# A change to a kernel

A Trainium2 kernel in raw Bass. Each change is traced through the code before it is run; then its result is given, and at the end why.

## The inputs

The reference program's inputs, by name, type and shape:

~~~text
L0_attn_x: float32 [1, 2048, 128]
L0_attn_W_disp: float32 [128, 256]
L0_attn_W_val: float32 [128, 128]
L0_attn_rel_pos_emb: float32 [64, 16]
L0_attn_W_strain: float32 [16, 16]
L0_attn_W_pos: float32 [16, 16]
L0_attn_W_bond: float32 [16, 1]
L0_attn_W_dmg: float32 [16, 16]
L0_attn_b_dmg: float32 [16]
L0_attn_W_dmg_out: float32 [16, 1]
L0_attn_b_dmg_out: float32 [1]
L0_attn_W_cproj: float32 [128, 128]
L0_ffn_m1: float32 [128, 64]
L0_ffn_m2: float32 [64, 8, 64]
L0_ffn_mb: float32 [8, 64]
L0_ffn_w1: float32 [128, 8, 64]
L0_ffn_w2: float32 [64, 8, 128]
L0_ffn_b2: float32 [128]
L1_attn_in_proj_w: float32 [512, 128]
L1_attn_out_proj_w: float32 [128, 256]
L1_attn_conv_w_f: float32 [256, 4]
L1_attn_conv_b_f: float32 [256]
L1_attn_x_proj_w_f: float32 [40, 256]
L1_attn_dt_proj_w_f: float32 [256, 8]
L1_attn_dt_proj_b_f: float32 [256]
L1_attn_A_log_f: float32 [256, 16]
L1_attn_D_f: float32 [256]
L1_attn_conv_w_r: float32 [256, 4]
L1_attn_conv_b_r: float32 [256]
L1_attn_x_proj_w_r: float32 [40, 256]
L1_attn_dt_proj_w_r: float32 [256, 8]
L1_attn_dt_proj_b_r: float32 [256]
L1_attn_A_log_r: float32 [256, 16]
L1_attn_D_r: float32 [256]
L1_ffn_Wg: float32 [128, 128]
L1_ffn_bg: float32 [128]
L1_ffn_We: float32 [8, 128, 128]
L1_ffn_be: float32 [8, 128]
L2_attn_in_proj_w: float32 [384, 128]
L2_attn_in_proj_b: float32 [384]
L2_attn_out_proj_w: float32 [128, 128]
L2_attn_out_proj_b: float32 [128]
L2_attn_Qp_w: float32 [64, 128]
L2_attn_Qp_b: float32 [64]
L2_attn_Kp_w: float32 [64, 128]
L2_attn_Kp_b: float32 [64]
L2_attn_Vp_w: float32 [128, 128]
L2_attn_Vp_b: float32 [128]
L2_attn_lam: float32 []
L2_attn_ff1_w: float32 [512, 128]
L2_attn_ff1_b: float32 [512]
L2_attn_ff2_w: float32 [128, 512]
L2_attn_ff2_b: float32 [128]
L2_attn_ln1_g: float32 [128]
L2_attn_ln1_b: float32 [128]
L2_attn_ln2_g: float32 [128]
L2_attn_ln2_b: float32 [128]
L2_ffn_w1_w: float32 [512, 128]
L2_ffn_w1_s: float32 [512]
L2_ffn_w2_w: float32 [512, 128]
L2_ffn_w2_s: float32 [512]
L2_ffn_h1_w: float32 [512, 512]
L2_ffn_h1_s: float32 [512]
L2_ffn_h2_w: float32 [512, 512]
L2_ffn_h2_s: float32 [512]
L2_ffn_w3_w: float32 [128, 512]
L2_ffn_w3_s: float32 [128]
L3_attn_w_qkv: float32 [384, 128]
L3_attn_w_o: float32 [128, 128]
L3_ffn_w_gate: int32 [384, 128]
L3_ffn_w_up: int32 [384, 128]
L3_ffn_w_down: int32 [128, 384]
~~~

## The kernel

This version passes the check below. Parts that the changes do not touch are left out, as marked.

~~~python
from contextlib import ExitStack
import concourse.bass as bass
from concourse import mybir
P = 128
T = 2048
TB = T // P
C = 128
CH = 512
NCH = T // CH
F32 = mybir.dt.float32
BF16 = mybir.dt.bfloat16
I32 = mybir.dt.int32
# ... lines 13 to 32 left out
    def sb(self, name, shape, dt=F32):
        return self.ctx.enter_context(self.nc.sbuf_tensor(f"{self.tag}_{name}", shape, dt))
# ... lines 35 to 62 left out
def layernorm_transpose(nc, g, tag, load=None, src=None, affine=None, natural=None, transposed=True):
    src = g.X if src is None else src
    with ExitStack() as ctx:
# ... lines 66 to 74 left out
        norm_ready, tr_ready, ht_ready = r.sem("norm_ready"), r.sem("tr_ready"), r.sem("ht_ready")
        scale_ready, norm_act = r.sem("scale_ready"), r.sem("norm_act_ready")
        nm = r.sb("minus_mean", [P, TB])
        loads = r.sem("weights_loaded")
        with nc.Block() as block:
            @block.sync
            def _(sp):
                if load is not None:
                    n = load(sp, loads)
                    sp.wait_ge(loads, 16 * n)
            @block.vector
            def _(dve):
                step = Steps(dve, steps)
                for b in range(TB):
                    last = dve.bn_stats(st[:, b, :], src[:, b, :])
                step(last)
                for b in range(TB):
                    last = dve.bn_aggr(mv[:, b, :], st[:, b, :])
                step(last)
                step(dve.tensor_scalar(ve[:, :], mv[:, :, 1], 1.0e-5, None, ALU.add))
                dve.nop().then_inc(var_ready, 1)
                dve.wait_ge(std_ready, 1)
                step(dve.reciprocal(rs[:, :], sd[:, :]))
                step(dve.tensor_tensor(tmp[:, :], rs[:, :], rs[:, :], ALU.mult))
                step(dve.tensor_tensor(tmp[:, :], tmp[:, :], ve[:, :], ALU.mult))
                step(dve.tensor_scalar(tmp[:, :], tmp[:, :], -0.5, 1.5, ALU.mult, ALU.add))
                step(dve.tensor_tensor(rs[:, :], rs[:, :], tmp[:, :], ALU.mult))
                dve.scalar_tensor_tensor(nm[:, :], mv[:, :, 0], -1.0, rs[:, :], ALU.mult, ALU.mult).then_inc(scale_ready, 1)
                plain = affine is None
                for b in range(0, TB, 2):
                    ins = dve.tensor_scalar(xn[:, b, :], src[:, b, :], mv[:, b, 0:1], rs[:, b:b + 1], ALU.subtract, ALU.mult)
                    if plain:
                        ins.then_inc(norm_ready, 1)
                if not plain:
                    step(ins)
                    dve.wait_ge(norm_act, TB // 2)
                    step(dve.tensor_tensor(xn[:, :, :], xn[:, :, :], affine[0].unsqueeze(1).broadcast_to([P, TB, C]), ALU.mult))
                    dve.tensor_tensor(xn[:, :, :], xn[:, :, :], affine[1].unsqueeze(1).broadcast_to([P, TB, C]), ALU.add).then_inc(norm_ready, TB // 2)
                for q in range(1, NCH if transposed else 1, 2):
                    dve.wait_ge(tr_ready, q + 1)
                    dve.tensor_copy(g.hT[:, q * CH:(q + 1) * CH], g.ps[:, q * CH:(q + 1) * CH]).then_inc(ht_ready, 1)
            @block.scalar
            def _(act):
                act.wait_ge(var_ready, 1)
                act.activation(sd[:, :], ve[:, :], ACT.Sqrt).then_inc(std_ready, 1)
                act.wait_ge(scale_ready, 1)
                for b in range(1, TB, 2):
                    act.activation(xn[:, b, :], src[:, b, :], ACT.Identity, bias=nm[:, b:b + 1], scale=rs[:, b:b + 1]).then_inc(norm_act, 1)
                for q in range(0, NCH if transposed else 0, 2):
                    act.wait_ge(tr_ready, q + 1)
                    act.copy(g.hT[:, q * CH:(q + 1) * CH], g.ps[:, q * CH:(q + 1) * CH]).then_inc(ht_ready, 1)
            @block.tensor
            def _(pe):
                for b in range(TB if transposed else 0):
                    pe.wait_ge(norm_ready if b % 2 == 0 or affine is not None else norm_act, b // 2 + 1 if affine is None else TB // 2)
                    last = pe.transpose(g.ps[:, b * P:(b + 1) * P], xn[:, b, :], g.ident[:, :])
                    if b % 4 == 3:
                        last.then_inc(tr_ready, 1)
def bond_attention(nc, g, I):
    NH, HS, BD, W = 16, 8, 16, 64
    HH = P // BD
    PAD = W
    UB = 2 * W
    NPH = 2 * NCH
    GPP = W // 16
    TPG = 8
    TPP = GPP * TPG
    NT = NPH * TPP
    ND, NP_, NBT = 4, 4, 4
    ON_DVE = ((4, 5, 6, 7), (3, 4, 5, 6, 7))
    RING = (4, 5, 6)
    VB = 7
    with ExitStack() as ctx:
        r = Room(nc, ctx, "l0a")
        A = r.sb("A", [P, 2, 2, PAD + T])
        atb = r.sb("a_of_t", [P, 2, CH])
        wbs = r.sb("reducers", [P, 2, 4, 32])
        wc4 = r.sb("wcomb", [C, 2, 2, P])
        wv = r.sb("wv", [C, C])
        wc = r.sb("wc", [C, C])
# ... lines 155 to 160 stand in the diff
        band = nc.dram_tensor("l0a_band", [2, 4, P, UB * HH], F32, kind="Internal").ap()
        band_zeroed = r.sem("band_zeroed")
        with ExitStack() as ctx2:
            r2 = Room(nc, ctx2, "l0w")
            wd = r2.sb("wd", [C, 2 * P])
            wdT = r2.sb("wdT", [P, 2, C])
            wrep = r2.sb("wrep", [P, 2, BD])
            wblk = r2.sb("wblk", [P, 2, P])
            wpos = r2.sb("wpos", [BD, BD])
            wposr = r2.sb("wposr", [BD, HH, BD])
            relT = r2.sb("relT", [BD, W])
            wo = r2.sb("wo", [P, 2])
            bm = r2.sb("bm", [P, HH])
            bdo = r2.sb("bdo", [P, 1])
            def load(sp, s):
                n = 0
                def ld(dst, src):
                    nonlocal n
                    n += 1
                    sp.dma_start(dst, src, allow_slow_non_contiguous=True).then_inc(s, 16)
                ld(wd[:, :], I["L0_attn_W_disp"])
                ld(wv[:, :], I["L0_attn_W_val"])
                ld(wc[:, :], I["L0_attn_W_cproj"])
                ld(wpos[:, :], I["L0_attn_W_pos"])
                ld(relT[:, :], I["L0_attn_rel_pos_embT"])
                def each_head(dst, src):
                    ld(dst, src.unsqueeze(0).broadcast_to([HH, *src.shape]))
                each_head(wrep[:, 0, :], I["L0_attn_W_dmg"])
                each_head(wrep[:, 1, :], I["L0_attn_W_strain"])
                each_head(wo[:, 0:1], I["L0_attn_W_dmg_out"])
                each_head(wo[:, 1:2], I["L0_attn_W_bond"])
                each_head(bd[:, :], I["L0_attn_b_dmg"].rearrange("(a b) -> a b", b=1))
                ld(bdo[:, :], I["L0_attn_b_dmg_out"].rearrange("(a b) -> a b", b=1).broadcast_to([P, 1]))
                return n
            sel, zr = r2.sem("mask_steps"), r2.sem("zeroed")
            with nc.Block() as block:
                @block.vector
                def _(dve):
                    dve.memset(zero[:, :], 0.0).then_inc(zr, 1)
                    dve.memset(wbs[:, :, :, :], 0.0)
                    dve.memset(A[:, :, :, 0:PAD], 0.0)
                    dve.memset(V[:, :, :, HS:HS + 1], 1.0)
                    dve.memset(VS[:, :, :, HS:HS + 1], 1.0)
                    dve.memset(VS[0:W, 0, :, 0:HS], 0.0)
                @block.gpsimd
                def _(pool):
                    pool.memset(bm[:, :], 1.0).then_inc(sel, 1)
                    pool.wait_ge(sel, 1)
                    pool.affine_select(out=bm[:, :], in_=bm[:, :], compare_op=ALU.is_ge, fill=0.0, base=0,
                                       pattern=[[-BD, HH]], channel_multiplier=1).then_inc(sel, 1)
                    pool.wait_ge(sel, 2)
                    pool.affine_select(out=bm[:, :], in_=bm[:, :], compare_op=ALU.is_ge, fill=0.0, base=BD - 1,
                                       pattern=[[BD, HH]], channel_multiplier=-1)
                @block.sync
                def _(sp):
                    sp.wait_ge(zr, 1)
                    for par in range(2):
                        for b in range(4):
                            sp.dma_start(band[par, b], zero[:, :]).then_inc(band_zeroed, 16)
            layernorm_transpose(nc, g, "ln0", load)
            built, tr_ps, tr_sb = r2.sem("blocks_built"), r2.sem("wd_transposed"), r2.sem("wdT_copied")
            comb, comb_sb, pos_ps = r2.sem("weights_combined"), r2.sem("weights_copied"), r2.sem("pos_in_psum")
            with nc.Block() as block:
                @block.tensor
                def _(pe):
                    for hf in range(2):
                        mm = pe.transpose(g.ps[:, hf * P:(hf + 1) * P], wd[:, hf * P:(hf + 1) * P], g.ident[:, :])
                    mm.then_inc(tr_ps, 1)
                    pe.wait_ge(built, 1)
                    pe.matmul(g.ps[:, 2 * CH:2 * CH + W], wposr[:, :, :].rearrange("k h c -> k (h c)"), relT[:, :],
                              start=True, stop=True).then_inc(pos_ps, 1)
                    pe.wait_ge(tr_sb, 1)
                    for hf in range(2):
                        for k in range(2):
                            n = 2 * hf + k
                            mm = pe.matmul(g.ps[:, CH + n * P:CH + (n + 1) * P], wdT[:, hf, :], wblk[:, k, :], start=True, stop=True)
                    mm.then_inc(comb, 1)
                @block.vector
                def _(dve):
                    for k in range(2):
                        dve.tensor_tensor(wblk[:, k, :].rearrange("p (h c) -> p h c", c=BD),
                                          wrep[:, k, :].unsqueeze(1).broadcast_to([P, HH, BD]),
                                          bm[:, :].unsqueeze(2).broadcast_to([P, HH, BD]), ALU.mult)
                    dve.tensor_copy(wposr[:, :, :], wpos[:, :].unsqueeze(1).broadcast_to([BD, HH, BD])).then_inc(built, 1)
                    dve.wait_ge(tr_ps, 1)
                    dve.tensor_copy(wdT[:, :, :].rearrange("p h c -> p (h c)"), g.ps[:, 0:2 * P]).then_inc(tr_sb, 1)
                    for k in range(2):
# ... lines 248 to 253 stand in the diff
                    dve.tensor_copy(wc4[:, :, :, :].rearrange("c a b m -> c (a b m)"), g.ps[:, CH:2 * CH])
        dd = r.sb("diff_dve", [P, ND, 4, CH])
        dp = r.sb("diff_pool", [P, NP_, 4, CH])
        th = r.sb("tanh", [P, 2, CH])
        L = r.sb("logits", [P, 2 * GPP, CH])
        E = r.sb("exps", [P, 4, W, HH])
        mx = r.sb("maxima", [P, 4, HH])
        bn = r.sb("band_rows", [P, 4, UB, HH])
        bt = r.sb("band_transposed", [P, NBT, 4, P])
        O = r.sb("o", [P, 4, C])
        OT = r.sb("oT", [C, CH])
        rs = r.sb("inverse_sums", [P, 4, HH])
        diff_dve, diff_pool = r.sem("diff_dve"), r.sem("diff_pool")
        gelu_done, reduced = r.sem("gelu_done"), r.sem("reduced")
        tanh_done, logit_done = r.sem("tanh_done"), r.sem("logit_done")
        at_ready, atb_ready = r.sem("a_of_t_in_psum"), r.sem("a_of_t_in_sbuf")
        filled, emptied = r.sem("ring_filled"), r.sem("ring_emptied")
        maxd, expd = r.sem("max_done"), r.sem("exp_done")
        raw, masked = r.sem("first_block_copied"), r.sem("first_block_masked")
        written, loaded = r.sem("band_written"), [r.sem("band_loaded%d" % b) for b in range(4)]
        v_ps, inv, o_done = r.sem("values_in_psum"), r.sem("sums_inverted"), r.sem("o_done")
        ot_ps, ot_sb, y_ps, x_done = r.sem("oT_in_psum"), r.sem("oT_copied"), r.sem("y_in_psum"), r.sem("x_added")
        AQ, LB, BU = 4, 4, 8
        uses = {}
        def use(*key):
            return uses.setdefault(key, len(uses))
        def bank(n):
            return g.ps[:, n * CH:(n + 1) * CH]
        on_dve = [s for s in range(NT) if s % TPG in ON_DVE[s // TPG % 2]]
        on_pool = [s for s in range(NT) if s % TPG not in ON_DVE[s // TPG % 2]]
        turn_dve = {s: i for i, s in enumerate(on_dve)}
        turn_pool = {s: i for i, s in enumerate(on_pool)}
        assert GPP % 2 == 0
        def slot(s):
            if s in turn_dve:
                return dd[:, turn_dve[s] % ND, :, :], diff_dve, turn_dve[s]
            return dp[:, turn_pool[s] % NP_, :, :], diff_pool, turn_pool[s]
        def place(s):
            p, rest = divmod(s, TPP)
            dg, rest = divmod(rest, TPG)
            k, n = divmod(rest, 4)
            return p, p // 2, p % 2, dg, k, n
        def window(s):
            p, q, hf, dg, k, n = place(s)
            first = A[:, hf, k, q * CH + 16 * dg + n + 1:q * CH + 16 * dg + n + 2]
            return bass.AP(first.tensor, first.offset, [list(first.ap[0]), [4, 4], [1, CH]])
        with nc.Block() as block:
            @block.tensor
            def _(pe):
                def claim(*key):
                    u = use(*key)
                    if u >= len(RING):
                        pe.wait_ge(emptied, u - len(RING) + 1)
                    return bank(RING[u % len(RING)])
                def a_rows(q, hf, k):
                    out = claim("a", q, hf, k)
                    pe.matmul(out, wc4[:, hf, k, :], g.hT[:, q * CH:(q + 1) * CH], start=True, stop=True).then_inc(filled, 1)
                def values_rows(q, shifted):
                    out = claim("v", q, shifted)
                    for b in range(4):
                        t0 = (4 * q + b) * P - (W if shifted else 0)
                        o = out[:, b * P:(b + 1) * P]
                        if t0 < 0:
                            mm = pe.matmul(o[W:P, :], g.hT[:, 0:W], wv[:, :], start=True, stop=True)
                        else:
                            mm = pe.matmul(o, g.hT[:, t0:t0 + P], wv[:, :], start=True, stop=True)
                    mm.then_inc(filled, 1)
                def logits_transpose(p, b):
                    out = claim("l", p, b)
                    pe.wait_ge(logit_done, GPP * (p + 1))
                    for dg in range(GPP):
                        mm = pe.transpose(out[:, dg * P:(dg + 1) * P], L[:, p % 2 * GPP + dg, b * P:(b + 1) * P], g.ident[:, :])
                    mm.then_inc(filled, 1)
                def band_transpose(p, i):
                    b, hq = divmod(i, 2)
                    out = claim("b", p, i)
                    pe.wait_ge(loaded[b], 16 * (p + 1))
                    for h in range(4):
                        mm = pe.transpose(out[:, h * P:(h + 1) * P], bn[:, b, :, 4 * hq + h], g.ident[:, :])
                    mm.then_inc(filled, 1)
                def values(p, i):
                    q, hf = divmod(p, 2)
                    b, hq = divmod(i, 2)
                    pe.wait_ge(emptied, use("b", p, i) + 1)
                    if i == 0 and p > 0:
                        pe.wait_ge(o_done, p)
                        if hf == 0:
                            pe.wait_ge(x_done, q)
                    for h in range(4):
                        col = (b * HH + 4 * hq + h) * (HS + 1)
                        for s in range(2):
                            v = VS if s == 0 else V
                            mm = pe.matmul(g.ps[s * W:(s + 1) * W, VB * CH + col:VB * CH + col + HS + 1],
                                           bt[:, i % NBT, h, s * W:(s + 1) * W], v[:, 4 * q + b, hf * HH + 4 * hq + h, :],
                                           start=True, stop=True)
                    mm.then_inc(v_ps, 1)
                def o_transpose(q):
                    pe.wait_ge(o_done, 2 * q + 2)
                    for b in range(4):
                        mm = pe.transpose(g.ps[:, VB * CH + b * P:VB * CH + (b + 1) * P], O[:, b, :], g.ident[:, :])
                    mm.then_inc(ot_ps, 1)
                def project(q):
                    pe.wait_ge(ot_sb, q + 1)
                    for b in range(4):
                        mm = pe.matmul(g.ps[:, VB * CH + b * P:VB * CH + (b + 1) * P], OT[:, b * P:(b + 1) * P], wc[:, :],
                                       start=True, stop=True)
                    mm.then_inc(y_ps, 1)
                def tail(w, off):
                    q, hf = divmod(w, 2)
                    if w >= 2 and off < 4:
                        band_transpose(w - 2, 4 + off)
                    if w >= 2 and 1 <= off <= 8:
                        values(w - 2, off - 1)
                    if 1 <= w <= NPH and 5 <= off <= 8:
                        logits_transpose(w - 1, off - 5)
                    if w >= 2 and off == 14 and hf == 1:
                        o_transpose(q - 1)
                    if w < NPH and off == 15 and hf == 1 and q + 1 < NCH:
                        for n in range(AQ):
                            a_rows(q + 1, n // 2, n % 2)
                    if w < NPH and off == 17 and hf == 0:
                        values_rows(q, 0)
                        values_rows(q, 1)
                    if w >= 2 and off == 20 and hf == 1:
                        project(q - 1)
                    if 1 <= w <= NPH and off >= 28:
                        band_transpose(w - 1, off - 28)
                for n in range(AQ):
                    a_rows(0, n // 2, n % 2)
                for s in range(NT):
                    p, q, hf, dg, k, n = place(s)
                    ge, _, _ = slot(s)
                    pe.wait_ge(gelu_done, s + 1)
                    if n == 0 and s >= TPG:
                        pe.wait_ge(tanh_done if k == 0 else logit_done, s // TPG)
                    for c in range(4):
                        mm = pe.matmul(g.ps[32 * c:32 * c + 32, (2 + k) * CH:(3 + k) * CH], wbs[:, k, n, :], ge[:, c, :],
                                       start=(n == 0), stop=(n == 3))
                    mm.then_inc(reduced, 1)
                    tail(p, s % TPP)
                for w in range(NPH, NPH + 2):
                    for off in range(TPP):
                        tail(w, off)
            @block.vector
            def _(dve):
                def a_copy(q, hf, k):
                    u = use("a", q, hf, k)
                    dve.wait_ge(filled, u + 1)
                    dve.tensor_copy(A[:, hf, k, PAD + q * CH:PAD + (q + 1) * CH], bank(RING[u % len(RING)])).then_inc(emptied, 1)
                def values_copy(q, shifted):
                    u = use("v", q, shifted)
                    dve.wait_ge(filled, u + 1)
                    src = bank(RING[u % len(RING)]).rearrange("p (b h e) -> p b h e", b=4, e=HS)
                    if shifted and q == 0:
                        dve.tensor_copy(VS[:, 1:4, :, 0:HS], src[:, 1:4, :, :])
                        dve.tensor_copy(VS[W:P, 0, :, 0:HS], src[W:P, 0, :, :]).then_inc(emptied, 1)
                    else:
                        dve.tensor_copy((VS if shifted else V)[:, 4 * q:4 * q + 4, :, 0:HS], src).then_inc(emptied, 1)
                def a_of_t(p):
                    q, hf = divmod(p, 2)
                    at = slice(PAD + q * CH, PAD + (q + 1) * CH)
                    if p:
# ... lines 416 to 428 stand in the diff
                        dve.wait_ge(filled, use("l", p - 2, LB - 1) + 1)
                    dve.wait_ge(tanh_done, gi + 1)
                    dve.wait_ge(reduced, TPG * (gi + 1))
                    dve.scalar_tensor_tensor(L[:, gi % (2 * GPP), :], th[:, gi % 2, :], -5.0, bank(3), ALU.mult,
                                             ALU.add).then_inc(logit_done, 1)
                def subtract_max(p, b):
                    u = use("l", p, b)
                    dve.wait_ge(filled, u + 1)
                    if b == 0 and p >= 1:
                        dve.wait_ge(written, 32 * p)
                    raw_l = bank(RING[u % len(RING)]).rearrange("p (d h) -> p d h", h=HH)
                    if p // 2 == 0 and b == 0:
                        dve.tensor_copy(E[:, 0, :, :], raw_l).then_inc(raw, 1)
                        dve.wait_ge(masked, p + 1)
                        raw_l = E[:, 0, :, :]
                    dve.tensor_reduce(mx[:, b, :], raw_l.rearrange("p d h -> p h d"), AX, ALU.max).then_inc(maxd, 1)
                    dve.wait_ge(maxd, LB * p + b + 1)
                    dve.tensor_tensor(E[:, b, :, :], raw_l, mx[:, b, :].unsqueeze(1).broadcast_to([P, W, HH]),
                                      ALU.subtract).then_inc(emptied, 1)
                def band_copy(p, i):
                    u = use("b", p, i)
                    dve.wait_ge(filled, u + 1)
                    if BU * p + i >= NBT:
                        dve.wait_ge(v_ps, BU * p + i - NBT + 1)
                    dve.tensor_copy(bt[:, i % NBT, :, :].rearrange("p h t -> p (h t)"), bank(RING[u % len(RING)])).then_inc(emptied, 1)
                def normalise(p):
                    q, hf = divmod(p, 2)
                    dve.wait_ge(v_ps, BU * (p + 1))
                    if hf == 0 and q:
                        dve.wait_ge(ot_ps, q)
                    vp = g.ps[:, VB * CH:VB * CH + 4 * HH * (HS + 1)].rearrange("p (b h e) -> p b h e", b=4, e=HS + 1)
                    dve.reciprocal(rs[:, :, :], vp[:, :, :, HS:HS + 1].rearrange("p b h e -> p b (h e)")).then_inc(inv, 1)
                    dve.wait_ge(inv, p + 1)
                    dve.tensor_tensor(O[:, :, hf * W:(hf + 1) * W].rearrange("p b (h e) -> p b h e", e=HS), vp[:, :, :, 0:HS],
                                      rs[:, :, :].unsqueeze(3).broadcast_to([P, 4, HH, HS]), ALU.mult).then_inc(o_done, 1)
                def o_copy(q):
                    dve.wait_ge(ot_ps, q + 1)
                    if q:
                        dve.wait_ge(y_ps, q)
                    dve.tensor_copy(OT[:, :], bank(VB)).then_inc(ot_sb, 1)
                def add(q):
                    dve.wait_ge(y_ps, q + 1)
                    x = g.X[:, 4 * q:4 * q + 4, :].rearrange("p b c -> p (b c)")
                    dve.tensor_tensor(x, x, bank(VB), ALU.add).then_inc(x_done, 1)
                def tail(w, off):
                    q, hf = divmod(w, 2)
                    if off % TPG == 5 and 0 < w * GPP + off // TPG <= NT // TPG:
                        logits(w * GPP + off // TPG - 1)
                    if w >= 2 and 4 <= off < 12:
                        band_copy(w - 2, off - 4)
                    if 1 <= w <= NPH and 13 <= off <= 16:
                        subtract_max(w - 1, off - 13)
                    if w >= 2 and off == 16:
                        normalise(w - 2)
                    if w >= 2 and off == 22 and hf == 1:
                        o_copy(q - 1)
# ... lines 485 to 492 stand in the diff
                    if w >= 2 and off == 28 and hf == 1:
# ... lines 494 to 500 stand in the diff
                        a_of_t(p)
                    tail(p, s % TPP)
                    if s not in turn_dve:
                        continue
                    out, _, i = slot(s)
                    if s % TPP == ON_DVE[0][0]:
                        dve.wait_ge(at_ready, p + 1)
                    if i >= ND:
                        dve.wait_ge(reduced, on_dve[i - ND] + 1)
                    src = window(s)
                    if k == 0:
                        dve.tensor_tensor(out, src, bank(0).unsqueeze(1).broadcast_to([P, 4, CH]), ALU.subtract).then_inc(diff_dve, 1)
                        continue
                    for c in range(4):
                        d = 16 * dg + 4 * c + n
                        ins = dve.scalar_tensor_tensor(out[:, c, :], src[:, c, :], pos[:, d:d + 1], bank(1), ALU.add, ALU.subtract)
                    ins.then_inc(diff_dve, 1)
                for w in range(NPH, NPH + 2):
                    for off in range(TPP):
                        tail(w, off)
            @block.gpsimd
            def _(pool):
                for s in range(NT):
                    p, q, hf, dg, k, n = place(s)
                    if s % TPP == 5 and 1 <= p <= 2:
                        pool.wait_ge(raw, p)
                        pool.affine_select(out=E[:, 0, :, :], in_=E[:, 0, :, :], compare_op=ALU.is_ge, fill=NEG,
                                           base=1 - W, pattern=[[1, W], [0, HH]], channel_multiplier=1).then_inc(masked, 1)
                    if s in turn_dve:
                        continue
                    out, _, i = slot(s)
                    if s % TPP == 0:
                        pool.wait_ge(atb_ready, p + 1)
                    if i >= NP_:
                        pool.wait_ge(reduced, on_pool[i - NP_] + 1)
                    pool.tensor_tensor(out, window(s), atb[:, p % 2, :].unsqueeze(1).broadcast_to([P, 4, CH]),
                                       ALU.subtract).then_inc(diff_pool, 1)
            @block.scalar
            def _(act):
# ... lines 540 to 547 stand in the diff
                        gi = s // TPG
                        act.wait_ge(reduced, TPG * gi + 4)
                        if gi >= 2:
                            act.wait_ge(logit_done, gi - 1)
                        act.activation(th[:, gi % 2, :], bank(2), ACT.Tanh, bias=hb[:, :], scale=0.5).then_inc(tanh_done, 1)
                    ge, sem, i = slot(s)
                    act.wait_ge(sem, i + 1)
                    act.activation(ge, ge, ACT.Gelu).then_inc(gelu_done, 1)
                exps(NPH - 1)
            @block.sync
            def _(sp):
                sp.wait_ge(band_zeroed, 16 * 8)
                for p in range(NPH):
                    sp.wait_ge(expd, p + 1)
                    if p >= 2:
                        for b in range(4):
                            sp.wait_ge(loaded[b], 16 * (p - 1))
                    for s in range(2):
                        dst = bass.AP(band.tensor, (p % 2 * 4 * P + s * W) * UB * HH + HH,
                                      [[(UB + 1) * HH, W], [P * UB * HH, 4], [1, W * HH]])
                        sp.dma_start(dst, E[s * W:(s + 1) * W, :, :, :].rearrange("p b d h -> p b (d h)")).then_inc(written, 16)
                    sp.wait_ge(written, 32 * (p + 1))
                    for b in range(4):
                        if p >= 1:
                            sp.wait_ge(filled, use("b", p - 1, 2 * b + 1) + 1)
                        sp.dma_start(bn[:, b, :, :].rearrange("p u h -> p (u h)"), band[p % 2, b]).then_inc(loaded[b], 16)
                for b in range(4):
                    sp.wait_ge(loaded[b], 16 * NPH)
def masked_ffn(nc, g, I):
    D1, D2, DL = 8, 64, 64
    DF = D1 * D2
    KC = DF // P
    with ExitStack() as ctx:
        r = Room(nc, ctx, "l0f")
        m1 = r.sb("m1", [C, DL])
        m2 = r.sb("m2", [DL + 1, DF])
        w1 = r.sb("w1", [C, DF])
        w2 = r.sb("w2", [P, KC, C])
        b2 = r.sb("b2", [P, C])
        pri = r.sb("pri", [P, D2])
        lr = r.sb("lr", [DL + 1, T])
        def load(sp, s):
            sp.dma_start(m1[:, :], I["L0_ffn_m1"]).then_inc(s, 16)
            sp.dma_start(m2[0:DL, :], I["L0_ffn_m2"].rearrange("l x y -> l (x y)")).then_inc(s, 16)
            sp.dma_start(m2[DL:DL + 1, :], I["L0_ffn_mb"].rearrange("(a x) y -> a (x y)", a=1)).then_inc(s, 16)
            sp.dma_start(w1[:, :], I["L0_ffn_w1"].rearrange("d x y -> d (x y)")).then_inc(s, 16)
            sp.dma_start(w2[:, :, :], I["L0_ffn_w2T"].rearrange("x y c -> (x y) c").rearrange("(k p) c -> p k c", p=P)).then_inc(s, 16)
            sp.dma_start(b2[:, :], I["L0_ffn_b2"].rearrange("(a c) -> a c", a=1).broadcast_to([P, C])).then_inc(s, 16)
            return 6
        layernorm_transpose(nc, g, "ln1", load)
        mx = r.sb("mx", [P, 2, D1])
        px = r.sb("px", [P, 2, D1])
        eq = r.sb("eq", [P, 2, DF])
        pr = r.sb("pr", [P, 2, DF])
        mid = r.sb("mid", [P, 2, DF])
        midT = r.sb("midT", [P, 2, DF])
        lr_ps, lr_sb, const, steps = r.sem("lr_in_psum"), r.sem("lr_copied"), r.sem("const_ready"), r.sem("steps")
        lgt, up, hot, tied, act_ready = r.sem("logits_in_psum"), r.sem("mid_in_psum"), r.sem("equal_found"), r.sem("priority_ready"), r.sem("mid_masked")
        tr, mt, yps, xad, eqd = r.sem("mid_transposed"), r.sem("midT_copied"), r.sem("y_in_psum"), r.sem("x_added"), r.sem("logits_read")
        xb = r.sem("x_biased")
        with nc.Block() as block:
            @block.gpsimd
            def _(pool):
                pool.iota(pri[:, :], [[-1, D2]], base=D2, channel_multiplier=0, allow_small_or_imprecise_dtypes=True).then_inc(const, 1)
                pool.tensor_tensor(g.X[:, :, :], g.X[:, :, :], b2[:, :].unsqueeze(1).broadcast_to([P, TB, C]), ALU.add).then_inc(xb, 1)
                pool.wait_ge(const, 2)
                for b in range(TB):
                    pool.wait_ge(hot, b + 1)
                    if b >= 2:
                        pool.wait_ge(act_ready, b - 1)
                    pool.tensor_tensor(pr[:, b % 2, :].rearrange("p (x y) -> p x y", x=D1), eq[:, b % 2, :].rearrange("p (x y) -> p x y", x=D1),
                                       pri[:, :].unsqueeze(1).broadcast_to([P, D1, D2]), ALU.mult).then_inc(tied, 1)
            @block.tensor
            def _(pe):
                for q in range(NCH):
                    mm = pe.matmul(g.ps[0:DL, q * CH:(q + 1) * CH], m1[:, :], g.hT[:, q * CH:(q + 1) * CH], start=True, stop=True)
                mm.then_inc(lr_ps, 1)
                pe.wait_ge(lr_sb, 1)
                pe.wait_ge(const, 2)
# ... lines 627 to 706 left out
def mamba(nc, g, I):
# ... lines 708 to 712 left out
    with ExitStack() as ctx:
# ... lines 714 to 721 left out
        Al = r.sb("A", [P, 2, HV, NS])
# ... lines 723 to 747 left out
        with ExitStack() as ctx1:
# ... lines 749 to 757 left out
            with nc.Block() as block:
# ... lines 759 to 788 left out
                def _(act):
# ... lines 790 to 804 left out
                    for i in range(2):
                        for h in range(HV):
# ... lines 807 to 810 left out
                            act.activation(dtx[:, i, h, :], g.ps[:, h * T:(h + 1) * T], ACT.Relu, bias=bdt[:, i, h:h + 1]).then_inc(asteps, 1)
                            act.activation(e[:, h, :], g.ps[:, h * T:(h + 1) * T], ACT.Abs, bias=bdt[:, i, h:h + 1]).then_inc(vcp, 1)
# ... lines 813 to 821 left out
                def _(dve):
# ... lines 823 to 827 left out
                    for n in range(2 * HV):
                        i, h = divmod(n, HV)
# ... lines 830 to 838 left out
                    for i in range(2):
# ... lines 840 to 842 left out
                        for h in range(HV):
# ... lines 844 to 846 left out
                            step(dve.scalar_tensor_tensor(u[:, h, :], u[:, h, :], 1.0, e[:, h, :], ALU.subtract, ALU.subtract))
                            step(dve.tensor_tensor(dt[:, i, h, :], dt[:, i, h, :], u[:, h, :], ALU.subtract))
# ... lines 849 to 858 left out
        with ExitStack() as ctx2:
# ... lines 860 to 869 left out
            def place(m):
                gr, rest = divmod(m, SPG)
                n, h = divmod(rest, HV)
# ... lines 873 to 960 left out
        with ExitStack() as ctx3:
# ... lines 962 to 964 left out
            with nc.Block() as block:
# ... lines 966 to 981 left out
                def _(act):
                    for n in range(HV * NCH):
                        act.wait_ge(zps, n + 1)
                        h, q = divmod(n, NCH)
                        act.activation(sz[:, h, q * CH:(q + 1) * CH], g.ps[:, n * CH:(n + 1) * CH], ACT.Silu).then_inc(szd, 1)
                @block.vector
                def _(dve):
                    for n in range(HV * NCH):
                        h, q = divmod(n, NCH)
# ... lines 991 to 996 left out
def gated_experts(nc, g, I):
    E = 8
    with ExitStack() as ctx:
# ... lines 1000 to 1026 left out
        with nc.Block() as block:
# ... lines 1028 to 1071 left out
            def _(dve):
# ... lines 1073 to 1081 left out
                dve.tensor_tensor(lg[:, :, :], lg[:, :, :], bc(mx[:, :]), ALU.subtract).then_inc(sub, 1)
# ... lines 1083 to 1100 left out
def head_attention(nc, g, tag, wqkv, bias, q_scale, k_scale, out_scale, O):
# ... lines 1102 to 1107 left out
    with ExitStack() as ctx:
# ... lines 1109 to 1121 left out
        def split_guard(dve, step, split):
            for p_ in range(3):
                step(dve.tensor_copy(mp[:, p_, :], mT[:, :]))
                if p_ < 2:
                    step(dve.tensor_tensor(mT[:, :], mT[:, :], mp[:, p_, :], ALU.subtract))
# ... lines 1127 to 1141 left out
        with ExitStack() as ctx1:
# ... lines 1143 to 1154 left out
            with nc.Block() as block:
# ... lines 1156 to 1185 left out
                def _(act):
                    for i, s in enumerate((q_scale, k_scale)):
                        act.wait_ge(qps, i + 1)
                        b = 0.0 if bias is None else bias[i]
                        act.activation(f32[:, i, :], g.ps[:, i * T:(i + 1) * T], ACT.Identity, bias=b, scale=s).then_inc(qcp, 1)
                    for n, (i, s) in enumerate(((1, k_scale), (0, q_scale))):
                        if n:
                            act.wait_ge(nps, 1)
                        b = 0.0 if bias is None else bias[i]
                        act.activation(sq[:, :], g.ps[:, i * T:(i + 1) * T], ACT.Square, bias=b, scale=s).then_inc(squared, 1)
# ... lines 1196 to 1198 left out
                def _(dve):
# ... lines 1200 to 1202 left out
                    for i in range(2):
                        dve.wait_ge(qcp, i + 1)
                        for q in range(NCH):
# ... lines 1206 to 1209 left out
                            for p_ in range(3):
                                step(dve.tensor_copy(pt[:, m % 2, p_, :], f32[:, i, cols]))
                                if p_ < 2:
                                    step(dve.tensor_tensor(f32[:, i, cols], f32[:, i, cols], pt[:, m % 2, p_, :], ALU.subtract))
# ... lines 1214 to 1228 left out
                    if bias is None:
                        dve.tensor_copy(vdst, vsrc).then_inc(vcp, 1)
                    else:
                        for b in range(TB):
                            ins = dve.tensor_tensor(Va[:, b, :, 0:HS], g.ps[:, b * P:(b + 1) * P].rearrange("p (h e) -> p h e", e=HS),
                                                    bias[2].rearrange("p (h e) -> p h e", e=HS), ALU.add)
                        ins.then_inc(vcp, 1)
                @block.sync
                def _(sp):
# ... lines 1238 to 1240 left out
                    for m in range(2 * NCH):
                        i, q = divmod(m, NCH)
# ... lines 1243 to 1313 left out
        with ExitStack() as ctx3:
# ... lines 1315 to 1332 left out
            with nc.Block() as block:
                @block.tensor
                def _(pe):
                    def slot_free(seg, turn):
                        before = seg * TURNS + turn - NST
                        s_, t_ = divmod(before, TURNS)
# ... lines 1339 to 1344 left out
                    def scores(n, j):
                        seg, kt = divmod(n, TB)
                        hg, qc = divmod(seg, NQ)
# ... lines 1348 to 1357 left out
                    def values(n, c):
                        seg, kt = divmod(n, TB)
# ... lines 1360 to 1378 left out
                    for n in range(NSEG * TB):
                        seg, kt = divmod(n + 1, TB)
# ... lines 1381 to 1401 left out
                def _(act):
                    with act.Fori(0, NSEG // 2) as pair:
                        for u in range(2 * TB):
                            odd, kt = divmod(u, TB)
# ... lines 1406 to 1412 left out
                def _(dve):
# ... lines 1414 to 1416 left out
                    def finish(seg, i, slot):
                        hg, qc = divmod(seg, NQ)
# ... lines 1419 to 1441 left out
def find_cut(nc, g, E, kk, Z, var, cut, need, general):
    ITERS, A = 6, TB // 2
    AIM = kk - 4.4
    SPREAD = 90.0
    with ExitStack() as ctx:
# ... lines 1447 to 1461 left out
        with nc.Block() as block:
            @block.scalar
            def _(act):
                act.activation(sd[:, :], var, ACT.Sqrt).then_inc(sdr, 1)
                with act.Fori(0, ITERS) as i:
                    for b in range(A, TB):
                        if b == A:
                            act.wait_ge(probe, i + 1)
                        if b >= A + 2:
                            act.wait_ge(counted, i * A + (b - A - 1))
                        act.activation(junka[:, b % 2, :], E[:, b, :], ACT.Sign, bias=nt[:, b:b + 1], accum_out=at[:, 1, b:b + 1]).then_inc(counted, 1)
                    act.wait_ge(counted, i * A + A)
            @block.vector
            def _(dve):
# ... lines 1476 to 1486 left out
                PER = 7 + A + 1 + 7 + 1 + 3 + 1 + 3
                with dve.Fori(0, ITERS) as i:
                    step.enter(i, PER)
                    step(dve.tensor_tensor(w[:, :, :], hi[:, :, :], lo[:, :, :], ALU.subtract))
                    step(dve.reciprocal(w[:, 1, :], w[:, 1, :]))
                    step(dve.scalar_tensor_tensor(w[:, 1, :], lo[:, 1, :], AIM, w[:, 1, :], ALU.subtract, ALU.mult))
                    step(dve.tensor_scalar(w[:, 1, :], w[:, 1, :], -0.2, -0.8, ALU.min, ALU.max))
                    step(dve.tensor_tensor(w[:, 0, :], w[:, 0, :], w[:, 1, :], ALU.mult))
                    step(dve.tensor_tensor(at[:, 0, :], lo[:, 0, :], w[:, 0, :], ALU.subtract))
                    step(dve.tensor_scalar(nt[:, :], at[:, 0, :], -1.0, None, ALU.mult))
                    dve.sem_inc(probe, 1)
                    for b in range(A):
                        step(dve.tensor_scalar(junk[:, b % 2, :], E[:, b, :], at[:, 0, b:b + 1], 0.0, ALU.is_ge, ALU.add, accum_out=at[:, 1, b:b + 1]))
                    dve.wait_ge(counted, i * A + A)
                    step(dve.tensor_scalar(at[:, 1, A:TB], at[:, 1, A:TB], 0.5, T * 0.5, ALU.mult, ALU.add))
# ... lines 1502 to 1509 left out
                    for end, sign in ((lo, 1.0), (hi, -1.0)):
                        if sign < 0:
                            step(dve.tensor_scalar(u[:, :], u[:, :], -1.0, 1.0, ALU.mult, ALU.add))
                        step(dve.tensor_tensor(d[:, :, :], at[:, :, :], end[:, :, :], ALU.subtract))
# ... lines 1514 to 1516 left out
                for b in range(A, TB):
                    step(dve.tensor_scalar(junk[:, b % 2, :], E[:, b, :], cut[:, b:b + 1], 0.0, ALU.is_ge, ALU.add, accum_out=at[:, 1, b:b + 1]))
                step(dve.tensor_scalar(need[:, A:TB], at[:, 1, A:TB], -1.0, float(kk), ALU.mult, ALU.add))
# ... lines 1520 to 1546 left out
def keep_by_bisection(dve, steps, E, kk, room, kept):
    ITERS = 31
# ... lines 1549 to 1570 left out
    for b in range(TB):
        e = E[:, b, :]
        step(dve.tensor_scalar(rank[:, :], e, hi[:, b:b + 1], None, ALU.is_ge))
        step(dve.scalar_tensor_tensor(tie[:, :], e, lo[:, b:b + 1], rank[:, :], ALU.is_ge, ALU.subtract))
# ... lines 1575 to 1579 left out
def dual_attention(nc, g, I):
# ... lines 1581 to 1583 left out
    with ExitStack() as ctx:
# ... lines 1585 to 1666 left out
        with ExitStack() as ctx1:
# ... lines 1668 to 1678 left out
            with ExitStack() as ctx2:
# ... lines 1680 to 1684 left out
                with nc.Block() as block:
# ... lines 1686 to 1712 left out
                    def _(act):
                        for i, s in enumerate((R ** -0.5, 1.0)):
                            act.wait_ge(qps, i + 1)
                            act.activation(qk[0:R, i, :], g.ps[0:R, i * T:(i + 1) * T], ACT.Identity, bias=bp[:, i:i + 1], scale=s).then_inc(qcp, 1)
                        for b in range(TB):
                            act.wait_ge(mxd, b + 1)
                            half = (b + 1) % 2
                            act.activation(E[:, b, :], g.ps[:, half * T:(half + 1) * T], ACT.Exp, bias=mx[:, b:b + 1],
# ... lines 1721 to 1742 left out
            with ExitStack() as ctx3:
# ... lines 1744 to 1753 left out
                with nc.Block() as block:
                    @block.tensor
                    def _(pe):
# ... lines 1757 to 1764 left out
                        def turn(n):
                            q, kt = divmod(n, TB)
# ... lines 1767 to 1774 left out
                        def weigh(n):
                            q, kt = divmod(n, TB)
# ... lines 1777 to 1790 left out
                    def _(pool):
                        flag = pool.value_load(general[0:1, 0:1], min_val=0, max_val=1)
                        with pool.If(flag < 1):
                            for b in range(TB):
                                pool.wait_ge(found, b + 1)
                                pool.tensor_tensor(E[:, b, :], E[:, b, :], rest[:, b % 2, :], ALU.subtract).then_inc(kept, 1)
                    @block.scalar
                    def _(act):
# ... lines 1799 to 1801 left out
                        for q in range(NCH):
                            for kt in range(TB):
# ... lines 1804 to 1810 left out
                                if kt % 4 == 3:
# ... lines 1812 to 1815 left out
                                    act.activation(junk[:, :], E[:, b, :], ACT.Identity, accum_out=ssum[:, b:b + 1]).then_inc(summed, 1)
# ... lines 1817 to 1837 left out
        with ExitStack() as ctx4:
# ... lines 1839 to 1853 left out
            with nc.Block() as block:
# ... lines 1855 to 1871 left out
                def _(act):
                    for n in range(K * NCH):
                        m, q = n % K, n // K
                        act.wait_ge(fps, n + 1)
                        act.activation(hb[:, m, q * CH:(q + 1) * CH], g.ps[:, (n % 4) * CH:(n % 4 + 1) * CH], ACT.Relu, bias=b1[:, m:m + 1]).then_inc(rel, 1)
# ... lines 1877 to 1890 left out
def ternary_ffn(nc, g, I):
    H = 512
    K = H // P
    with ExitStack() as ctx:
# ... lines 1895 to 1920 left out
        with nc.Block() as block:
# ... lines 1922 to 1957 left out
            def _(act):
# ... lines 1959 to 1963 left out
                for i in range(2 * N1):
                    layer, n = divmod(i, N1)
# ... lines 1966 to 2052 left out
    S = T
# ... lines 2054 to 2098 left out
def build_program(nc, I, out, layers=LAYERS):
# ... lines 2100 to 2131 left out
    I = {k[3:]: nc.dram_tensor(k, a.shape, mybir.dt.from_np(a.dtype), kind="ExternalInput").ap() for k, a in arrays.items()}
# ... lines 2133 to 2136 left out
~~~

## The check

Each version is built for the chip and then run in the instruction-level simulator with its race detector on. The run must end, and the outputs must be finite and agree with the reference within bounds. A version can fail by a data race, a semaphore race, a deadlock, NaN or inf, wrong values, a read of memory that it has not written, or a refusal by the build. The simulator fills memory that was never written with NaN and refuses most reads of bytes that still belong to an earlier tile.

## Change 1, to the kernel above

~~~diff
--- before.py
+++ after.py
@@ -155,6 +155,7 @@
         pos = r.sb("pos", [P, W])
         bd = r.sb("bd", [P, 1])
         hb = r.sb("half_bdo", [P, 1])
+        nbd = r.sb("minus_bd", [P, 1])
         V = r.sb("val", [P, TB, NH, HS + 1])
         VS = r.sb("val_shifted", [P, TB, NH, HS + 1])
         zero = r.sb("zero", [P, HH * UB])
@@ -248,6 +249,7 @@
                         for n in range(4):
                             dve.tensor_scalar(wbs[:, k, n, 8 * n:8 * n + 8], bm[:, :], wo[:, k:k + 1], None, ALU.mult)
                     dve.tensor_scalar(hb[:, :], bdo[:, :], 0.5, None, ALU.mult)
+                    dve.tensor_scalar(nbd[:, :], bd[:, :], -1.0, None, ALU.mult)
                     dve.wait_ge(pos_ps, 1)
                     dve.tensor_copy(pos[:, :], g.ps[:, 2 * CH:2 * CH + W])
                     dve.wait_ge(comb, 1)
@@ -416,13 +418,6 @@
                         dve.wait_ge(diff_dve, turn_dve[p * TPP + 4])
                     dve.tensor_scalar(bank(0), A[:, hf, 0, at], bd[:, :], None, ALU.subtract)
                     dve.tensor_copy(bank(1), A[:, hf, 1, at]).then_inc(at_ready, 1)
-                def a_of_t_sbuf(p):
-                    q, hf = divmod(p, 2)
-                    dve.wait_ge(emptied, use("a", q, 1, 1) + 1)
-                    if p >= 2:
-                        dve.wait_ge(diff_pool, turn_pool[(p - 1) * TPP])
-                    dve.tensor_scalar(atb[:, p % 2, :], A[:, hf, 0, PAD + q * CH:PAD + (q + 1) * CH], bd[:, :], None,
-                                      ALU.subtract).then_inc(atb_ready, 1)
                 def logits(gi):
                     p = gi // GPP
                     if p >= 2 and gi % GPP == 0:
@@ -485,8 +480,6 @@
                     if w < NPH and off == 23 and hf == 1 and q + 1 < NCH:
                         for n in range(AQ):
                             a_copy(q + 1, n // 2, n % 2)
-                    if w + 1 < NPH and off == 24:
-                        a_of_t_sbuf(w + 1)
                     if w < NPH and off == 25 and hf == 0:
                         values_copy(q, 0)
                         values_copy(q, 1)
@@ -494,7 +487,6 @@
                         add(q - 1)
                 for n in range(AQ):
                     a_copy(0, n // 2, n % 2)
-                a_of_t_sbuf(0)
                 for s in range(NT):
                     p, q, hf, dg, k, n = place(s)
                     if s % TPP == 0:
@@ -540,8 +532,18 @@
                 def exps(p):
                     act.wait_ge(emptied, use("l", p, LB - 1) + 1)
                     act.activation(E[:, :, :, :], E[:, :, :, :], ACT.Exp).then_inc(expd, 1)
+                def a_of_t_sbuf(p):
+                    q, hf = divmod(p, 2)
+                    act.wait_ge(emptied, use("a", q, 1, 1) + 1)
+                    if p >= 2:
+                        act.wait_ge(diff_pool, turn_pool[(p - 1) * TPP])
+                    act.activation(atb[:, p % 2, :], A[:, hf, 0, PAD + q * CH:PAD + (q + 1) * CH], ACT.Identity,
+                                   bias=nbd[:, :]).then_inc(atb_ready, 1)
+                a_of_t_sbuf(0)
                 for s in range(NT):
                     p, q, hf, dg, k, n = place(s)
+                    if p + 1 < NPH and s % TPP == 26:
+                        a_of_t_sbuf(p + 1)
                     if s % TPP == 18 and p >= 1:
                         exps(p - 1)
                     if s % TPG == 6:
~~~

### Trace

1. Hunks in order.
 - Hunk 1 adds an SBUF tile `nbd` [P,1].
 - Hunk 2 writes `nbd = -bd` on the vector queue in the weights block.
 - Hunk 3 deletes `a_of_t_sbuf` from the vector queue: a wait on `emptied`, a wait on `diff_pool`, a write of `atb`, an increment of `atb_ready`.
 - Hunk 4 deletes its call at off 24.
 - Hunk 5 deletes the call `a_of_t_sbuf(0)` between the first `a_copy` calls and the main loop.
 - Hunk 6 puts the function on the scalar queue as an Identity activation with bias `nbd`, called before the loop and at `s % TPP == 26`.

2. `nbd`. It is a tile of 4 bytes per partition, so no space sum is needed. The writer is `dve.tensor_scalar(nbd[:, :], bd[:, :], -1.0, None, ALU.mult)`, in the same block and queue as the write of `hb`. Its source `bd` is loaded in the layernorm block, where sync waits `loads` to 16·n. The reader sits in the later block, just as `act.activation(th..., bias=hb[:, :])` reads `hb`. The name is created through `r`, which outlives `ctx2`. It is written before it is read.

3. Operand legality and value. ACTIVATE computes func(scale·in + bias), and the Trainium skill's page "ScalarE: Activation LUTs" allows a [128,1] pointer bias. Identity of A + (−bd) equals A − bd in fp32. `atb[:, p % 2, :]` is [P,512] and the A slice is [P,512]. The value is the same.

4. Numbers for the new waits. W=64 gives GPP=4, TPG=8, TPP=32, and NPH=8. The tensor block is traced first, so `use("a",0,0,0)` to `use("a",0,1,1)` are 0 to 3. Scalar's `a_of_t_sbuf(0)` waits `emptied >= 4`, which the four vector copies meet. At p=0, s=26 it prepares phase 1 with the same q=0, so the wait is already met. At p=1, s=26 it prepares phase 2 (q=1) and needs `a_copy(1,1,1)`, issued by vector in its tail at off 23.

5. Could that new scalar wait hang? Scalar stops before gelu of off 26. Tensor issues `a_rows(q + 1, ...)` at off 15, after `gelu_done` for off 15, and its fourth claim needs the first copy emptied. Vector's tail at 23 precedes its own diff of 23. Its diff at 22 needs `reduced` for the entry four earlier in `on_dve` (…13, 14, 15, 20, 21, 22), which is off 14. Logits at off 21 need `reduced` through off 15 and the tanh issued at scalar off 14. None of these needs scalar past 26, so there is no cycle.

6. Could atb be overwritten under the pool's read? Slot p%2 was last read in phase p−2. The wait `diff_pool >= turn_pool[(p - 1) * TPP]` counts every pool turn before phase p−1; offset 0 is a pool turn, so the key exists. For p=2 this is `turn_pool[32]`, all of phase 0. Pool waits `atb_ready, p + 1` at `s % TPP == 0`, and scalar is now the only incrementer, in order. For the last preparation, p=7 made at phase 6, s=218, all earlier pool diffs had already been awaited for gelu. That closes it.

7. Now the removed block's waits. `a_of_t_sbuf(0)` on vector held `dve.wait_ge(emptied, use("a", q, 1, 1) + 1)`, that is `emptied >= 4`. It stood between the four `a_copy` writes of A and the loop. What else reads A on vector next? At s=0 the loop runs `a_of_t(0)`: `if p:` skips its only wait, `diff_dve`, then `dve.tensor_scalar(bank(0), A[:, hf, 0, at], ...)` and `dve.tensor_copy(bank(1), A[:, hf, 1, at])` follow. With hf=0 and at=64..576, these bytes are exactly what `a_copy(0,0,0)` and `a_copy(0,0,1)` write.

8. Is another wait left that orders them? Each `a_copy` waits `filled, u + 1`, with u+1 = 1, 2, 3, 4. Tensor's claim for u=3 waits `emptied >= 3 - 3 + 1 = 1`. So vector's `filled >= 4` implies, through the tensor queue, that copy 0 has completed. That covers the read of `A[:, 0, 0, ...]` for bank(0).

9. For the read of `A[:, 0, 1, ...]` the writer is copy 1, whose completion is `emptied = 2`. No tensor claim before `filled` 4 needs more than 1, and no wait on vector names `emptied` any longer. Scalar's new wait for 4 does not gate vector ahead of this read. So the copy into bank(1) follows the write of its own source with only queue order between.

10. Does queue order suffice? The Trainium skill's "VectorE: DVE Perf Modes" says the pipeline drain does not make a same-engine read-after-write safe, and that a semaphore is needed. It also says one intervening op removed the staleness measured there; here copies 2 and 3 and the bank(0) op intervene, so stale data may never show in values. A race detector asks for an ordering, though. The kernel itself follows this rule: `dve.wait_ge(maxd, LB * p + b + 1)` after a reduce, `dve.wait_ge(inv, p + 1)` after the reciprocal. The pair is unordered.

11. Later phases. For p=2 the copies are at off 23 of phase 1. Vector's diff at off 31 waits `reduced` for off 27, which needs gelu 27, which scalar issues after its `emptied` wait at 26. That orders the copies before `a_of_t(2)`. Odd phases reuse the same q. Only phase 0 is exposed.

12. Window reads on vector begin at off 4 behind `at_ready, p + 1`, whose increment comes from an op later on the queue than all four copies. No earlier fault arises there.

13. Weighing: the arithmetic, counts, deadlock question and slot reuse all hold. The fault is the lost `emptied >= 4` wait on vector, which leaves `a_copy(0,0,1)` and the `tensor_copy` into bank(1) unordered on every schedule in phase 0. The forecast is a data race on A reported at that first read.

Verdict before the run: it fails with a data race (chance of passing: 8 in 100).

### Result

The version failed with a data race.

~~~text
RaceCondition: Single-core race (core 0)
READ(l0a_A) without proper synchronization with prior op WRITE(l0a_A) which is DVE instruction #75, but this READ is only synchronized with DVE instructions through #74.
Prior Instruction I-2931 : DVE TensorCopy wait:S[l0a_ring_filled]>=2 out=[dt.float32@l0a_A_set+2176:[[8448, 128], [1, 512]]] in=[dt.float32@ps_set+2560:[[4096, 128], [1, 512]]]  update:S[l0a_ring_emptied]++1
Current Instruction I-2937 : DVE TensorCopy out=[dt.float32@ps_set+512:[[4096, 128], [1, 512]]] in=[dt.float32@l0a_A_set+2176:[[8448, 128], [1, 512]]]  update:S[l0a_a_of_t_in_psum]++1
~~~

## Trying a fix

Step 9 found this: the write, DVE #75, is `a_copy(0,0,1)`, incrementing `emptied` to 2; the read is `a_of_t(0)`'s copy into `bank(1)`, ordered only through #74. Vector needs its completion wait back; inside `a_of_t` it covers every phase.

~~~diff
--- before.py
+++ after.py
@@ -417,4 +417,5 @@
                     if p:
                         dve.wait_ge(diff_dve, turn_dve[p * TPP + 4])
+                    dve.wait_ge(emptied, use("a", q, 1, 1) + 1)
                     dve.tensor_scalar(bank(0), A[:, hf, 0, at], bd[:, :], None, ALU.subtract)
                     dve.tensor_copy(bank(1), A[:, hf, 1, at]).then_inc(at_ready, 1)
~~~

In phase 0 the patched wait asks for `emptied >= 4`, which all four copies must complete before either read of A. Later phases wait on copies already issued earlier on the vector queue, so no cycle arises, and the `use` keys already exist from the tensor trace. No space is added. The remaining risk is a second fault around `atb` on the scalar queue, but its waits were recounted and hold. Chance of passing: 93 in 100.

The patched version passed the check.

The run confirms that a wait for all four copies ahead of both reads removes the race, with the scalar move kept whole; the patched version was not run on a chip. The patch cures the fault. Phase 0 holds the `bank(0)` write until the last copy has landed, as the deleted wait did. In later phases the printed waits already give that order, which no run tested alone; one wait where `a_of_t_sbuf(0)` stood would likewise cover phase 0.

## Why change 1 failed

The rule behind the message: a same-engine read on DVE needs the completion of its writer proved, by a wait or an explicit drain. "VectorE: DVE Perf Modes" likewise says that the pipeline drain after every op does not make such a read safe. Before the change, `a_of_t_sbuf(0)` on the vector queue supplied that proof for `a_of_t(0)`, which has no wait of its own in phase 0.

A chip run is not shown. That page reports staleness gone with one intervening op in its measured cases, and here two copies and the `bank(0)` op intervene, so harm is unsettled.

The trace in hindsight. Steps 7 to 9 decided it, and they hold. Step 10 held that stale data may never show in the values while the pair stays unordered; the message settles the checker's side, not the values or the chip's. The patched version keeps the moved scalar code unchanged, so its pass also supports steps 2 to 6 on `nbd`, operand legality, deadlock and slot reuse. Its added wait stands in every phase, so the pass does not test steps 11 and 12, which rest on the printed code alone. None of the deciding steps rested on left-out lines.

To carry over. When a block moves to another engine, list the waits that go with it and check which later instructions on the old queue relied on them, reads of that queue's own writes included. Follow each remaining wait back to the exact count it proves.
